# A change to a kernel

A Trainium2 kernel in Tile for eight cores. Each change is traced through the code before it is run; then its result is given, and at the end why.

## The inputs

From the reference program:

~~~python
kernel_name = 'mk_metaformer_d1_conv_nchw512_c7bd1d'
~~~

The reference program's inputs, by name, type and shape, before any split over the cores:

~~~text
x: bfloat16 [8, 512, 32, 32]
L0_conv_Wq: bfloat16 [512, 512]
L0_conv_bq: bfloat16 [512]
L0_conv_Wk: bfloat16 [512, 512]
L0_conv_bk: bfloat16 [512]
L0_conv_Wv: bfloat16 [512, 512]
L0_conv_bv: bfloat16 [512]
L0_conv_Wo: bfloat16 [512, 512]
L0_conv_bo: bfloat16 [512]
L0_ffn_Wa: bfloat16 [3, 160, 160]
L0_ffn_ba: bfloat16 [3, 160]
L0_ffn_Ws: bfloat16 [3, 160, 160]
L0_ffn_bs: bfloat16 [3, 160]
~~~

## The kernel

This version passes the check below.

~~~python
from concourse import bass, mybir
from concourse.kernels.custom_comms.operand import get_peer_info
from concourse.masks import make_identity
F32 = mybir.dt.float32
BF = mybir.dt.bfloat16
FP16 = mybir.dt.float16
I32 = mybir.dt.int32
AF = mybir.ActivationFunctionType
ALU = mybir.AluOpType
AX = mybir.AxisListType
ENG = mybir.EngineType
MAGIC = 12582912.0
RC_LO, RC_HI = 1e-25, 1e28
CORES = ("core_a", "core_b", "hbm")
CT_ORDER = [0, 2, 3, 1]
def input_shard_spec():
    return {"x": (CORES, None, None, None)}
def chip_cores(arm):
    by_rank = {}
    k = int(arm) - int(arm) % 8
    for p in range(8):
        other = type(arm)(k + p, n=512)
        by_rank[other.logical % 8] = other.pa
    return by_rank
def kernel(tc, ins, outs):
    nc = tc.nc
    with (
        tc.sbuf_pool(name="keep", bufs=1) as keep,
        tc.sbuf_pool(name="work", bufs=2) as work,
        tc.psum_pool(name="ps_s", bufs=2) as ps_s,
        tc.psum_pool(name="ps_o", bufs=2) as ps_o,
        tc.psum_pool(name="ps_m", bufs=2) as ps_m,
    ):
        every = [keep.tile([128, 7, 4, 512], BF, name=f"every{p}") for p in range(2)]
        early_cm = tc.sbuf_pool(name="early", bufs=1)
        with tc.collective(
            replica_groups=[list(range(8))], shared_outs=[e[:] for e in every], sems=6
        ) as cc:
            with tc.manual_schedule(engines={ENG.PE}):
                _body(tc, nc, ins, outs, keep, work, ps_s, ps_o, ps_m, every, cc, early_cm)
def _body(tc, nc, ins, outs, keep, work, ps_s, ps_o, ps_m, every, cc, early_cm):
    early = early_cm.__enter__()
    nc.scalar.preload_act_table_set("natural_log_exp_and_others")
    x = keep.tile([128, 4, 1024], BF, name="x")
    xd = ins["x"][0].rearrange("(t p) h w -> p t (h w)", p=128)
    for t in range(4):
        nc.sync.dma_start(out=x[:, t, :], in_=xd[:, t, :])
    wnat = {}
    for n in ("Wq", "Wk", "Wv", "Wo"):
        wnat[n] = (keep if n == "Wo" else early).tile([128, 4, 512], BF, name=f"nat{n}")
        if n == "Wo":
            continue
        nc.sync.dma_start(out=wnat[n][:], in_=ins["L0_conv_" + n][:, :].rearrange("(t p) c -> p t c", p=128))
    bq = keep.tile([128, 4], BF, name="bq")
    nc.gpsimd.dma_start(out=bq[:], in_=ins["L0_conv_bq"].rearrange("(t p) -> p t", p=128))
    brow = keep.tile([1, 2, 512], BF, name="brow")
    nc.gpsimd.dma_start(out=brow[:, 0, :], in_=ins["L0_conv_bv"].rearrange("(o c) -> o c", o=1))
    nc.gpsimd.dma_start(out=brow[:, 1, :], in_=ins["L0_conv_bo"].rearrange("(o c) -> o c", o=1))
    ident = keep.tile([128, 128], BF, name="ident")
    make_identity(nc, ident[:])
    ident16 = keep.tile([128, 128], FP16, name="ident16")
    nc.vector.tensor_copy(ident16[:], ident[:])
    mean_c = keep.tile([128, 1], BF, name="mean_c")
    nc.vector.memset(mean_c[:], 1.0 / 512)
    est_w = keep.tile([128, 128], BF, name="est_w")
    nc.vector.memset(est_w[:], -1.35 * 0.125 / 256)
    ones1 = keep.tile([1, 128], BF, name="ones1")
    nc.vector.memset(ones1[:], 1.0)
    ones_p = keep.tile([128, 1], BF, name="ones_p")
    nc.vector.memset(ones_p[:], 1.0)
    wT = {n: keep.tile([128, 4, 512], BF, name=f"t{n}") for n in ("Wq", "Wk", "Wv", "Wo")}
    def transpose_w(n, ct, on_act):
        if n != "Wo" and ct % 2 == 1:
            p = ps_o.tile([128, 4, 128], BF, name="p", tag="o")
        else:
            p = ps_m.tile([128, 4, 128], BF, name="p", tag="m")
        for ot in range(4):
            nc.tensor.transpose(p[:, ot, :], wnat[n][:, ot, 128 * ct:128 * ct + 128], ident[:])
        dst = wT[n][:, ct, :].rearrange("p (a b) -> p a b", a=4)
        if on_act:
            nc.scalar.activation(dst, p[:], AF.Copy)
        else:
            nc.vector.tensor_copy(dst, p[:])
    warm_src = keep.tile([128, 512], BF, name="warm_src")
    nc.vector.memset(warm_src[:], 0.0)
    def keep_warm(p, n):
        for i in range(n):
            nc.tensor.matmul(p, lhsT=warm_src[:, 0:128], rhs=warm_src[:], start=True, stop=True)
    def moments(sp, k0, n, veps, eps):
        nc.vector.tensor_tensor(out=veps, in0=sp[:, k0:k0 + n, 0], in1=sp[:, k0:k0 + n, 0], op=ALU.mult)
        nc.vector.tensor_tensor(out=veps, in0=sp[:, k0:k0 + n, 1], in1=veps, op=ALU.subtract)
        nc.vector.tensor_scalar(veps, veps, 0.0, eps, op0=ALU.max, op1=ALU.add)
    def repeat_rows(dst, rows, lo, n, width):
        for i in range(n):
            nc.tensor.matmul(dst[:, i // 4, 128 * (i % 4):128 * (i % 4) + 128],
                             lhsT=ident16[0:width, lo + i:lo + i + 1].to_broadcast([width, 128]), rhs=rows,
                             start=i % 4 == 0, stop=i % 4 == 3, skip_group_check=True)
    m_ps = ps_s.tile([128, 2, 512], F32, name="m_ps", tag="s")
    r_ps = ps_s.tile([128, 2, 512], F32, name="r_ps", tag="s")
    keep_warm(r_ps[:, 0, :], 6)
    xsq = early.tile([128, 4, 1024], BF, name="xsq")
    for t in range(4):
        nc.vector.tensor_tensor(out=xsq[:, t, :], in0=x[:, t, :], in1=x[:, t, :], op=ALU.mult)
    xn = keep.tile([128, 4, 1024], FP16, name="xn")
    sp_x = ps_o.tile([128, 8, 2], F32, name="sp_x", tag="o")
    for t in range(4):
        for w, src in enumerate((x, xsq)):
            for k in range(8):
                nc.tensor.matmul(sp_x[:, k, w:w + 1], lhsT=src[:, t, 128 * k:128 * k + 128], rhs=mean_c[:],
                                 start=t == 0 and w == 0 and k == 0, stop=t == 3 and w == 1 and k == 7, skip_group_check=True)
        if t < 3:
            keep_warm(r_ps[:, 0, :], 2)
    mv_x = early.tile([128, 8, 2], F32, name="mv_x")
    nc.vector.tensor_copy(mv_x[:], sp_x[:])
    veps_x = early.tile([128, 8], F32, name="veps_x")
    moments(mv_x, 0, 8, veps_x[:], 1e-6)
    mr_x = early.tile([128, 16], FP16, name="mr_x")
    nc.vector.tensor_copy(mr_x[:, 0:8], mv_x[:, :, 0])
    nc.scalar.activation(veps_x[:], veps_x[:], AF.Ln)
    nc.scalar.activation(mr_x[:, 8:16], veps_x[:], AF.Exp, scale=-0.5)
    for ct in range(2):
        transpose_w("Wq", ct, False)
    rows_ps = ps_o.tile([16, 128], FP16, name="rows_ps", tag="o")
    nc.tensor.transpose(rows_ps[:], mr_x[:], ident16[:])
    rows_x = early.tile([16, 128], FP16, name="rows_x")
    nc.vector.tensor_copy(rows_x[:], rows_ps[:])
    m16 = early.tile([128, 2, 64, 8], FP16, name="m16")
    r16 = early.tile([128, 2, 64, 8], FP16, name="r16")
    def by_par(ap):
        return ap.rearrange("p (cl par e) -> p par cl e", par=2, e=8)
    def normalize_x(par):
        for dst, src in ((m16, m_ps), (r16, r_ps)):
            nc.scalar.activation(dst[:, par], by_par(src[:].rearrange("p a b -> p (a b)"))[:, par], AF.Copy)
        for t in range(4):
            eng = nc.gpsimd if t == 3 else nc.vector
            xc = early.tile([128, 64, 8], FP16, name="xc", bufs=4)
            eng.tensor_tensor(out=xc[:], in0=by_par(x[:, t, :])[:, par], in1=m16[:, par], op=ALU.subtract)
            eng.tensor_tensor(out=xn[:, t, 512 * par:512 * par + 512].rearrange("p (a b) -> p a b", b=8), in0=xc[:], in1=r16[:, par],
                              op=ALU.mult)
    bv_rep = keep.tile([128, 512], F32, name="bv_rep")
    bo_rep = keep.tile([128, 512], F32, name="bo_rep")
    xb = keep.tile([128, 4, 1024], BF, name="xb")
    def bias_rows(i):
        p = ps_m.tile([128, 512], F32, name="p", tag="m")
        nc.tensor.matmul(p[:], lhsT=ones1[:], rhs=brow[:, i, :], start=True, stop=True)
        nc.scalar.activation((bv_rep, bo_rep)[i][:], p[:], AF.Copy)
        if i == 1:
            for t in range(4):
                for n in range(2):
                    nc.gpsimd.tensor_tensor(out=xb[:, t, 512 * n:512 * n + 512], in0=x[:, t, 512 * n:512 * n + 512],
                                            in1=bo_rep[:], op=ALU.add)
    qT = [keep.tile([128, 2048], FP16, name=f"qT{par}") for par in range(2)]
    kT = keep.tile([128, 4096], FP16, name="kT")
    v = keep.tile([128, 8, 8, 65], BF, name="v")
    nc.gpsimd.memset(v[:, :, :, 64:65], 1.0)
    def project_q(hp, par, on_act=False):
        p = ps_m.tile([128, 512], F32, name="p", tag="m")
        for t in range(4):
            nc.tensor.matmul(p[:], lhsT=wT["Wq"][:, t, 128 * hp:128 * hp + 128], rhs=xn[:, t, 512 * par:512 * par + 512],
                             start=t == 0, stop=t == 3)
        src = p[:].rearrange("p (cl a j) -> p cl a j", a=2, j=4)
        dst = qT[par][:, 512 * hp:512 * hp + 512].rearrange("p (a cl j) -> p cl a j", a=2, j=4)
        if on_act:
            nc.scalar.activation(dst, src, AF.Identity, bias=bq[:, hp:hp + 1])
        else:
            nc.vector.tensor_scalar(dst, src, bq[:, hp:hp + 1], None, op0=ALU.add)
    def project_k(hp, n, on_act=False):
        p = ps_m.tile([128, 512], F32, name="p", tag="m")
        for t in range(4):
            nc.tensor.matmul(p[:], lhsT=wT["Wk"][:, t, 128 * hp:128 * hp + 128], rhs=xn[:, t, 512 * n:512 * n + 512],
                             start=t == 0, stop=t == 3)
        if on_act:
            nc.scalar.activation(kT[:, 1024 * hp + 512 * n:1024 * hp + 512 * n + 512], p[:], AF.Copy)
        else:
            nc.vector.tensor_copy(kT[:, 1024 * hp + 512 * n:1024 * hp + 512 * n + 512], p[:])
    def project_v(kt):
        p = ps_m.tile([128, 512], F32, name="p", tag="m")
        for t in range(4):
            nc.tensor.matmul(p[:], lhsT=xn[:, t, 128 * kt:128 * kt + 128], rhs=wT["Wv"][:, t, :], start=t == 0, stop=t == 3)
        nc.vector.tensor_tensor(out=v[:, kt, :, 0:64], in0=p[:].rearrange("p (h d) -> p h d", h=8),
                                in1=bv_rep[:].rearrange("p (h d) -> p h d", h=8), op=ALU.add)
    shift = [keep.tile([128, 1], F32, name=f"shift{h}") for h in range(4)]
    rm = [keep.tile([128, 2], BF, name=f"rm{h}") for h in range(4)]
    def estimate_a(hp):
        for h in range(2):
            rows = slice(64 * h, 64 * h + 64)
            p = ps_m.tile([128, 128], F32, name="p", tag="m")
            nc.tensor.matmul(p[:], lhsT=qT[0][rows, 512 * hp:512 * hp + 512:4], rhs=kT[rows, 1024 * hp:1024 * hp + 512:4],
                             start=True, stop=True)
            nc.vector.tensor_reduce(rm[hp][:, h:h + 1], p[:], axis=AX.X, op=ALU.max)
    def estimate_b(hp):
        p2 = ps_m.tile([128, 1], F32, name="p2", tag="m")
        for h in range(2):
            nc.tensor.matmul(p2[:], lhsT=est_w[:], rhs=rm[hp][:, h:h + 1], start=h == 0, stop=h == 1)
        nc.vector.tensor_copy(shift[hp][:], p2[:])
    oT = [keep.tile([128, 2048], BF, name=f"oT{par}") for par in range(2)]
    rc_all = keep.tile([128, 8, 8], F32, name="rc_all")
    on_of = {}
    def normalize(par, hp, h, o):
        if h == 0:
            on_of[par, hp] = work.tile([128, 2, 2, 2, 64], BF, name="on")
        on = on_of[par, hp]
        ov = o[:, 0:260].rearrange("p (t e) -> p t e", e=65)
        rc = rc_all[:, 4 * par + hp, 4 * h:4 * h + 4]
        nc.vector.reciprocal(rc, ov[:, :, 64])
        nc.vector.tensor_tensor(
            out=on[:, h].rearrange("p c j d -> p j c d"),
            in0=ov[:, :, 0:64].rearrange("p (j c) d -> p j c d", j=2),
            in1=rc.rearrange("p (j c) -> p j c", j=2).unsqueeze(3).to_broadcast([128, 2, 2, 64]),
            op=ALU.mult)
    def transpose_o(par, hp):
        on = on_of[par, hp]
        p = ps_m.tile([128, 4, 128], BF, name="p", tag="m")
        for h in range(2):
            for c in range(2):
                nc.tensor.transpose(p[:, 2 * h + c, :], on[:, h, c].rearrange("p j d -> p (j d)"), ident[:])
        nc.vector.tensor_copy(oT[par][:, 512 * hp:512 * hp + 512], p[:].rearrange("p a b -> p (a b)"))
    def scores(par, hp, kt):
        s = ps_s.tile([128, 2, 512], F32, name="s", tag="s")
        for h in range(2):
            nc.tensor.matmul(s[:, h, :], lhsT=kT[64 * h:64 * h + 64, 1024 * hp + 128 * kt:1024 * hp + 128 * kt + 128],
                             rhs=qT[par][64 * h:64 * h + 64, 512 * hp:512 * hp + 512], start=True, stop=True)
        pt = work.tile([128, 2, 512], BF, name="pt", bufs=4)
        nc.scalar.activation(pt[:], s[:], AF.Exp, bias=shift[hp][:], scale=0.125)
        return pt
    def values(o, hp, h, kt, pt):
        for t in range(4):
            nc.tensor.matmul(o[:, 65 * t:65 * t + 65], lhsT=pt[:, h, 128 * t:128 * t + 128],
                             rhs=v[:, kt, 2 * hp + h, :], start=kt == 0 and t == 0, stop=kt == 7 and t == 3,
                             skip_group_check=True)
    def attention(groups, fillers, before):
        pts = {}
        o = {}
        for i in range(len(groups) + 1):
            for f in before.get(i, ()):
                f()
            if i < len(groups):
                par, hp, kt = groups[i]
                pts[i] = [scores(par, hp, kt), scores(par, hp, kt + 1)]
            fill = list(fillers.get(i, ()))
            half = len(fill) // 2 if i < len(groups) else 0
            for f in fill[:half]:
                f()
            if i > 0:
                par, hp, kt = groups[i - 1]
                for h in range(2):
                    if kt == 0:
                        o[h] = ps_o.tile([128, 512], F32, name="o", tag="o")
                    for d in range(2):
                        values(o[h], hp, h, kt + d, pts[i - 1][d])
                    if kt == 6:
                        normalize(par, hp, h, o[h])
            for f in fill[half:]:
                f()
    flag = [keep.tile([1, 1], I32, name=f"flag{par}") for par in range(2)]
    def check_sums(par):
        rcs = rc_all[:, 4 * par:4 * par + 4, :]
        inside = work.tile([128, 4, 8], F32, name="inside")
        nc.vector.tensor_scalar(inside[:], rcs, RC_LO, RC_HI, op0=ALU.max, op1=ALU.min)
        nc.vector.tensor_tensor(out=inside[:], in0=inside[:], in1=rcs, op=ALU.is_equal)
        low = work.tile([128, 1], BF, name="low")
        nc.vector.tensor_reduce(low[:], inside[:].rearrange("p a b -> p (a b)"), axis=AX.X, op=ALU.min)
        n_ok = ps_m.tile([1, 1], F32, name="n_ok", tag="m")
        nc.tensor.matmul(n_ok[:], lhsT=low[:], rhs=ones_p[:], start=True, stop=True)
        nc.vector.tensor_scalar(flag[par][:], n_ok[:], 127.5, None, op0=ALU.is_lt)
    def attention_by_row_max(par, scratch, scratch2):
        pr, ptx = scratch[:, 0:2, :], scratch[:, 2:4, :].rearrange("p a (b c) -> p (a b) c", c=128)
        ks, qs = scratch2[:, 0:2, :].bitcast(FP16), scratch2[:, 2, 0:128].bitcast(FP16)
        vf = v[:].rearrange("p k h e -> p k (h e)")
        s = st["idle"] if par == 1 else ps_s.tile([128, 2, 512], F32, name="s", tag="s")
        with tc.For_i(0, 4, 1) as hp, tc.For_i(0, 2, 1) as c:
            on = work.tile([128, 2, 128], BF, name="onx", bufs=1)
            nc.vector.tensor_copy(ks, kT[:, bass.ds(hp * 1024, 1024)].rearrange("p (a b) -> p a b", a=2))
            with tc.For_i(0, 2, 1) as a:
                nc.vector.tensor_copy(qs, qT[par][:, bass.ds(hp * 512 + c * 128 + a * 256, 128)])
                for h in range(2):
                    rows = slice(64 * h, 64 * h + 64)
                    for n in range(2):
                        nc.tensor.matmul(s[:, n, :], lhsT=qs[rows, :], rhs=ks[rows, n, :], start=True, stop=True)
                    top = work.tile([128, 1], F32, name="top")
                    nc.vector.tensor_reduce(top[:], s[:].rearrange("p a b -> p (a b)"), axis=AX.X, op=ALU.max)
                    nc.vector.tensor_scalar(top[:], top[:], -0.125, None, op0=ALU.mult)
                    nc.scalar.activation(pr, s[:], AF.Exp, bias=top[:], scale=0.125)
                    p = ps_m.tile([128, 8, 128], BF, name="p", tag="m")
                    for kt in range(8):
                        nc.tensor.transpose(p[:, kt, :], pr[:, kt // 4, 128 * (kt % 4):128 * (kt % 4) + 128], ident[:])
                    nc.vector.tensor_copy(ptx, p[:])
                    o = ps_m.tile([128, 65], F32, name="o", tag="m")
                    for kt in range(8):
                        nc.tensor.matmul(o[:], lhsT=ptx[:, kt, :], rhs=vf[:, kt, bass.ds(hp * 130 + 65 * h, 65)],
                                         start=kt == 0, stop=kt == 7)
                    rc = work.tile([128, 1], F32, name="rc")
                    nc.vector.reciprocal(rc[:], o[:, 64:65])
                    nc.vector.tensor_scalar(on[:, h, bass.ds(a * 64, 64)], o[:, 0:64], rc[:], None, op0=ALU.mult)
            p = ps_m.tile([128, 2, 128], BF, name="p", tag="m")
            for h in range(2):
                nc.tensor.transpose(p[:, h, :], on[:, h, :], ident[:])
                nc.vector.tensor_copy(oT[par][:, bass.ds(hp * 512 + c * 128 + 256 * h, 128)], p[:, h, :])
    nat1 = keep.tile([128, 3, 128], BF, name="nat1")
    nat2 = keep.tile([128, 3, 384], BF, name="nat2")
    nat3 = keep.tile([4, 384], BF, name="nat3")
    w1T = keep.tile([128, 3, 128], BF, name="w1T")
    w2T = keep.tile([128, 3, 3, 128], BF, name="w2T")
    w3T = keep.tile([128, 3, 4], BF, name="w3T")
    for tl in (nat1, nat2, nat3):
        nc.gpsimd.memset(tl[:], 0.0)
    for i, (wn, bn) in enumerate((("Wa", "ba"), ("Ws", "bs"))):
        w, b = ins["L0_ffn_" + wn], ins["L0_ffn_" + bn]
        col = lambda l, lo, hi: b[l, lo:hi].rearrange("(p o) -> p o", o=1)
        r = 256 + 32 * i
        q = nc.sync
        q.dma_start(out=nat1[:, i, 0:37], in_=w[0, 0:128, 0:37])
        q.dma_start(out=nat1[:, i, 37:38], in_=col(0, 0, 128))
        q.dma_start(out=nat1[32 * i:32 * i + 32, 2, 0:37], in_=w[0, 128:160, 0:37])
        q.dma_start(out=nat1[32 * i:32 * i + 32, 2, 37:38], in_=col(0, 128, 160))
        q.dma_start(out=nat2[:, i, 128 * i:128 * i + 128], in_=w[1, 0:128, 0:128])
        q.dma_start(out=nat2[:, i, r:r + 32], in_=w[1, 0:128, 128:160])
        q.dma_start(out=nat2[:, i, 320:321], in_=col(1, 0, 128))
        q.dma_start(out=nat2[32 * i:32 * i + 32, 2, 128 * i:128 * i + 128], in_=w[1, 128:160, 0:128])
        q.dma_start(out=nat2[32 * i:32 * i + 32, 2, r:r + 32], in_=w[1, 128:160, 128:160])
        q.dma_start(out=nat2[32 * i:32 * i + 32, 2, 320:321], in_=col(1, 128, 160))
        q.dma_start(out=nat3[2 * i:2 * i + 2, 128 * i:128 * i + 128], in_=w[2, 100:102, 0:128])
        q.dma_start(out=nat3[2 * i:2 * i + 2, r:r + 32], in_=w[2, 100:102, 128:160])
        q.dma_start(out=nat3[2 * i:2 * i + 2, 320:321], in_=col(2, 100, 102))
    nc.gpsimd.memset(nat1[64:65, 2, 37:38], 1.0)
    nc.gpsimd.memset(nat2[64:65, 2, 320:321], 1.0)
    for t in range(4):
        for a in range(2):
            nc.sync.dma_start(out=wnat["Wo"][:, t, :].rearrange("p (j a d) -> p j a d", a=2, j=4)[:, :, a],
                              in_=ins["L0_conv_Wo"][128 * t:128 * t + 128, 256 * a:256 * a + 256].rearrange("p (j d) -> p j d", j=4))
    def double_nat1():
        for i in range(3):
            nc.gpsimd.tensor_copy(nat1[:, i, 64:102], nat1[:, i, 0:38])
    def ffn_weights(u):
        p = ps_m.tile([128, 3, 128], BF, name="p", tag="m")
        if u == 0:
            for i in range(3):
                nc.tensor.transpose(p[:, i, :], nat1[:, i, :], ident[:])
            nc.vector.tensor_copy(w1T[:], p[:])
        elif u < 4:
            for ot in range(3):
                nc.tensor.transpose(p[:, ot, :], nat2[:, ot, 128 * (u - 1):128 * u], ident[:])
            nc.vector.tensor_copy(w2T[:, u - 1], p[:])
        else:
            for i in range(3):
                nc.tensor.transpose(p[:, i, 0:4], nat3[:, 128 * i:128 * i + 128], ident[0:4, 0:4])
            nc.vector.tensor_copy(w3T[:], p[:, :, 0:4])
    pw = keep.tile([128, 4, 16], BF, name="pw")
    iota = keep.tile([128, 16], F32, name="iota")
    for i in range(16):
        nc.gpsimd.memset(pw[:, :, i:i + 1], 16.0 - i)
        nc.gpsimd.memset(iota[:, i:i + 1], MAGIC + i)
    def project_out(par, hp):
        p = ps_m.tile([128, 512], F32, name="p", tag="m")
        for j in range(4):
            nc.tensor.matmul(p[:], lhsT=oT[par][:, 512 * hp + j:512 * hp + 512:4], rhs=wT["Wo"][:, j, :],
                             start=j == 0, stop=j == 3)
        nc.vector.tensor_tensor(out=tt[par][:, hp, :], in0=p[:], in1=xb[:, hp, 512 * par:512 * par + 512], op=ALU.add)
        eng = nc.vector if par == 1 and hp == 3 else nc.gpsimd
        eng.tensor_tensor(out=tsq[par][:, hp, :], in0=tt[par][:, hp, :], in1=tt[par][:, hp, :], op=ALU.mult)
    st = {}
    def small_psum(par, shape, dt, name):
        if par == 1:
            return ps_o.tile(shape, dt, name=name, tag="o")
        return ps_m.tile(shape, dt, name=name, tag="m")
    def first_tile(par):
        p = ps_m.tile([128, 4, 128], BF, name="p", tag="m")
        for k in range(4):
            nc.tensor.transpose(p[:, k, :], tt[par][:, 0, 128 * k:128 * k + 128], ident[:])
        nc.vector.tensor_copy(tT[par][:], p[:])
    def token_stats(par, hps):
        if ("sp", par) not in st:
            if par == 1:
                st["sp", par] = ps_s.tile([128, 4, 2], F32, name="sp", tag="s")
            else:
                st["sp", par] = ps_m.tile([128, 4, 2], F32, name="sp", tag="m")
        sp = st["sp", par]
        for hp in hps:
            for w, src in enumerate((tt[par], tsq[par])):
                for k in range(4):
                    nc.tensor.matmul(sp[:, k, w:w + 1], lhsT=src[:, hp, 128 * k:128 * k + 128], rhs=mean_c[:],
                                     start=hp == 0 and w == 0 and k == 0, stop=hp == 3 and w == 1 and k == 3, skip_group_check=True)
    def token_norm(par):
        mv = late.tile([128, 4, 2], F32, name="mv")
        nc.vector.tensor_copy(mv[:], st["sp", par][:])
        veps = late.tile([128, 4], F32, name="veps")
        moments(mv, 0, 4, veps[:], 1e-5)
        rs = late.tile([128, 4], F32, name="rs")
        nc.scalar.activation(rs[:], veps[:], AF.Ln)
        nc.scalar.activation(rs[:], rs[:], AF.Exp, scale=-0.5)
        th = late.tile([128, 4], F32, name="th")
        nc.vector.tensor_tensor(out=th[:], in0=veps[:], in1=rs[:], op=ALU.mult)
        nc.vector.scalar_tensor_tensor(out=th[:], in0=th[:], scalar=0.5, in1=mv[:, :, 0], op0=ALU.mult, op1=ALU.add)
        rw = late.tile([128, 8], FP16, name="rw")
        nc.vector.tensor_scalar(rw[:, 0:4], rs[:], 1.0, None, op0=ALU.add)
        mr = late.tile([128, 4], F32, name="mrt")
        nc.vector.tensor_tensor(out=mr[:], in0=mv[:, :, 0], in1=rs[:], op=ALU.mult)
        nc.vector.tensor_scalar(rw[:, 4:8], mr[:], -60000.0, 60000.0, op0=ALU.max, op1=ALU.min)
        st["mv"], st["rs"], st["th"], st["rw"] = mv, rs, th, rw
    def features(par):
        mv, rs, th, t0 = st["mv"], st["rs"], st["th"], tT[par]
        wt = late.tile([128, 4, 64], BF, name="wt")
        for k in range(4):
            nc.vector.scalar_tensor_tensor(out=wt[:, k, :], in0=t0[:, k, 16:80], scalar=th[:, k:k + 1],
                                           in1=pw[:].rearrange("p g i -> p (g i)"), op0=ALU.is_gt, op1=ALU.mult)
        top = late.tile([128, 4, 4], F32, name="top4")
        nc.vector.tensor_reduce(top[:].rearrange("p k (s b) -> p k b s", b=2),
                                wt[:].rearrange("p k (b s i) -> p k b s i", b=2, i=16), axis=AX.X, op=ALU.max)
        nib = late.tile([128, 4, 4], F32, name="nib")
        nc.vector.tensor_scalar(nib[:], top[:], -1.0, 16.0, op0=ALU.mult, op1=ALU.add)
        fv = st["feat", par][:].rearrange("p k (s c) -> p k s c", s=2)
        fks = st["feat", par][:].rearrange("p k (s c) -> p (k s) c", s=2)
        pairs = "p k (s b) -> p (k s) b"
        nc.vector.scalar_tensor_tensor(out=fks[:, :, 0:2], in0=top[:].rearrange(pairs, b=2), scalar=0.0,
                                       in1=nib[:].rearrange(pairs, b=2), op0=ALU.is_gt, op1=ALU.mult)
        xv = late.tile([128, 4, 2], F32, name="xv")
        nc.vector.tensor_tensor(out=xv[:], in0=t0[:, :, 105:107], in1=mv[:, :, 0:1].to_broadcast([128, 4, 2]), op=ALU.subtract)
        nc.vector.tensor_tensor(out=fv[:, :, :, 35:37], in0=xv[:].unsqueeze(2).to_broadcast([128, 4, 2, 2]),
                                in1=rs[:].unsqueeze(2).unsqueeze(3).to_broadcast([128, 4, 2, 2]), op=ALU.mult)
    def empty_features(par):
        feat = late.tile([128, 4, 128], BF, name="feat", bufs=1)
        nc.gpsimd.memset(feat[:], 0.0)
        nc.gpsimd.memset(feat[:, :, 37:38], 1.0)
        nc.gpsimd.memset(feat[:, :, 101:102], 1.0)
        st["feat", par] = feat
    def norm_rows(par):
        p = small_psum(par, [8, 128], FP16, "p")
        nc.tensor.transpose(p[:], st["rw"][:], ident16[:])
        rows = late.tile([8, 128], FP16, name="rows")
        nc.scalar.activation(rows[:], p[:], AF.Copy)
        r1 = late.tile([128, 512], FP16, name="r1")
        mr = late.tile([128, 512], FP16, name="mr2")
        for i, dst in enumerate((r1, mr)):
            pb = ps_m.tile([128, 1, 512], F32, name="pb", tag="m")
            repeat_rows(pb, rows[:], 4 * i, 4, 8)
            nc.scalar.activation(dst[:], pb[:, 0, :], AF.Copy)
        st["r1"], st["mr"] = r1, mr
    def results(par):
        r1, mr = st["r1"], st["mr"]
        for slot, ct in enumerate(CT_ORDER):
            eng = nc.gpsimd if slot == 3 else nc.vector
            c2 = late.tile([128, 512], BF, name="c2", bufs=2)
            eng.tensor_tensor(out=c2[:], in0=tt[par][:, ct, :], in1=r1[:], op=ALU.mult)
            eng.tensor_tensor(out=fin[par][:, slot, :], in0=c2[:], in1=mr[:], op=ALU.subtract)
    def hidden(par):
        feat = st["feat", par]
        pT = small_psum(par, [128, 4, 128], BF, "pT")
        for k in range(4):
            nc.tensor.transpose(pT[:, k, :], feat[:, k, :], ident[:])
        fT = late.tile([128, 512], BF, name="fT")
        nc.vector.tensor_copy(fT[:].rearrange("p (a b) -> p a b", a=4), pT[:])
        f = late.tile([128, 4, 3], F32, name="f")
        nc.vector.tensor_tensor(out=f[:], in0=tT[par][:, :, 0:3], in1=st["th"][:].unsqueeze(2).to_broadcast([128, 4, 3]), op=ALU.is_gt)
        msk = late.tile([128, 4, 2], F32, name="msk")
        tmp = late.tile([128, 4], F32, name="tmp")
        nc.vector.tensor_tensor(out=msk[:, :, 0], in0=f[:, :, 0], in1=f[:, :, 1], op=ALU.mult)
        nc.vector.tensor_tensor(out=tmp[:], in0=f[:, :, 0], in1=msk[:, :, 0], op=ALU.subtract)
        nc.vector.tensor_tensor(out=msk[:, :, 1], in0=tmp[:], in1=f[:, :, 2], op=ALU.mult)
        act1 = late.tile([128, 4], F32, name="act1")
        nc.vector.tensor_tensor(out=act1[:], in0=msk[:, :, 0], in1=msk[:, :, 1], op=ALU.add)
        act2 = late.tile([128, 4], F32, name="act2")
        nc.vector.tensor_scalar(act2[:], act1[:], 2.0, None, op0=ALU.mult)
        yield
        h1 = late.tile([128, 3, 2, 512], BF, name="h1")
        h2 = late.tile([128, 3, 2, 512], BF, name="h2")
        def relu(dst, src, k):
            if k % 2 == 0:
                nc.scalar.activation(dst, src, AF.Relu)
            else:
                nc.vector.tensor_scalar(dst, src, 0.0, None, op0=ALU.max)
        def hid_psum(s):
            if par == 1 and s == 1:
                return ps_o.tile([128, 512], F32, name="ph", tag="o")[:]
            return ps_m.tile([128, 512], F32, name="ph", tag="m")[:]
        for o in range(3):
            ph = [hid_psum(s) for s in range(2)]
            for s in range(2):
                nc.tensor.matmul(ph[s], lhsT=w1T[64 * s:64 * s + 64, o, :], rhs=fT[64 * s:64 * s + 64, :], start=True, stop=True)
            for s in range(2):
                relu(h1[:, o, s, :], ph[s], s)
            yield
        for o in range(3):
            dts = [(0, 2), (1, 2), (0, 1, 2)][o]
            for s in range(2):
                ph = hid_psum(s)
                for d in dts:
                    nc.tensor.matmul(ph, lhsT=w2T[:, d, o, :], rhs=h1[:, d, s, :], start=d == dts[0], stop=d == dts[-1])
                relu(h2[:, o, s, :], ph, s)
                yield
        py = small_psum(par, [128, 4, 2, 4], F32, "py")
        for k in range(4):
            for s in range(2):
                for d in range(3):
                    nc.tensor.matmul(py[:, k, s, :], lhsT=h2[:, d, s, 128 * k:128 * k + 128], rhs=w3T[:, d, :],
                                     start=k == 0 and s == 0 and d == 0, stop=k == 3 and s == 1 and d == 2, skip_group_check=True)
        ya = late.tile([128, 2, 4, 2, 2], F32, name="ya")
        for n in range(2):
            nc.vector.tensor_tensor(out=ya[:, n], in0=py[:, :, :, 2 * n:2 * n + 2],
                                    in1=msk[:, :, n].unsqueeze(2).unsqueeze(3).to_broadcast([128, 4, 2, 2]), op=ALU.mult)
        y = late.tile([128, 4, 2, 2], F32, name="y")
        nc.vector.tensor_tensor(out=y[:], in0=ya[:, 0], in1=ya[:, 1], op=ALU.add)
        rr = late.tile([128, 4, 2], F32, name="rr")
        nc.vector.tensor_scalar(rr[:], y[:, :, :, 0], 0.0, 15.0, op0=ALU.max, op1=ALU.min)
        rm_ = late.tile([128, 4, 2], F32, name="rm_")
        nc.vector.tensor_scalar(rm_[:], rr[:], MAGIC, None, op0=ALU.add)
        oh = late.tile([128, 4, 33], BF, name="oh")
        eq = late.tile([128, 4, 2, 16], F32, name="eq")
        nc.vector.tensor_tensor(out=eq[:], in0=rm_[:].unsqueeze(3).to_broadcast([128, 4, 2, 16]),
                                in1=iota[:].unsqueeze(1).unsqueeze(1).to_broadcast([128, 4, 2, 16]), op=ALU.is_equal)
        nc.vector.tensor_tensor(out=oh[:, :, 0:32], in0=eq[:].rearrange("p k s i -> p k (s i)"),
                                in1=act2[:].unsqueeze(2).to_broadcast([128, 4, 32]), op=ALU.mult)
        nc.vector.scalar_tensor_tensor(out=oh[:, :, 32], in0=y[:, :, 1, 1], scalar=0.5, in1=act1[:], op0=ALU.is_gt, op1=ALU.mult)
        yield
        pO = small_psum(par, [33, 4, 128], BF, "pO")
        for k in range(4):
            nc.tensor.transpose(pO[:, k, :], oh[:, k, :], ident[:])
        f1 = fin[par][0:33, 3, :]
        nc.vector.tensor_tensor(out=f1, in0=pO[:].rearrange("p a b -> p (a b)"), in1=f1, op=ALU.add)
    out_d = outs[0].rearrange("b (t p) h w -> p b t (h w)", p=128)
    PIECES = [[(0, 2, 0, 128)], [(2, 3, 0, 128), (3, 4, 33, 128)], [(3, 4, 0, 33)]]
    def send(par, parts):
        for arm in tc.SwitchCoreId([ENG.Pool, ENG.SP]):
            r = arm.logical % 8
            cores = chip_cores(arm)
            if r == 0 and par == 0 and 0 in parts:
                cc.wait_entry_barrier(synchronizes=[e[:] for e in every])
            for part in parts:
                sem = cc.sems[3 * par + part]
                if r != 0:
                    info = get_peer_info(arm.pa, cores[0])
                    for lo, hi, p0, p1 in PIECES[part]:
                        cc.remote_dma(every[par][p0:p1, r - 1, lo:hi, :], fin[par][p0:p1, lo:hi, :], remote_sem=sem,
                                      pid=info.peer_pid, routing_id=info.peer_routing_id, dma_engine_mask=info.peer_dma_mask)
                    continue
                cols = slice(512 * par, 512 * par + 512)
                for lo, hi, p0, p1 in PIECES[part]:
                    for slot in range(lo, hi):
                        nc.sync.dma_start(out=out_d[p0:p1, 0, CT_ORDER[slot], cols], in_=fin[par][p0:p1, slot, :])
                n_sem = sum(bin(get_peer_info(cores[q], arm.pa).peer_dma_mask).count("1") for q in range(1, 8))
                cc.wait_inc(sem, n_sem * len(PIECES[part]), acquire=[every[par][p0:p1, :, lo:hi, :] for lo, hi, p0, p1 in PIECES[part]])
                for lo, hi, p0, p1 in PIECES[part]:
                    for slot in range(lo, hi):
                        nc.sync.dma_start(out=out_d[p0:p1, 1:8, CT_ORDER[slot], cols], in_=every[par][p0:p1, :, slot, :])
    def later(f, *args):
        return lambda: f(*args)
    def add(i, *f):
        fillers[i].append(later(*f))
    def mend(par):
        again = nc.values_load(flag[par][:], min_val=0, max_val=1)
        with tc.If(again == 1):
            attention_by_row_max(par, tsq[1], tt[1])
            if par == 1:
                for hp in range(4):
                    project_out(1, hp)
                first_tile(1)
                token_stats(1, range(4))
    repeat_rows(m_ps, rows_x[:], 0, 8, 16)
    repeat_rows(r_ps, rows_x[:], 8, 8, 16)
    for ct in range(2, 4):
        transpose_w("Wq", ct, True)
    normalize_x(0)
    for ct in range(4):
        transpose_w("Wk", ct, True)
    for ct in range(4):
        transpose_w("Wv", ct, True)
    project_k(0, 0, True)
    project_q(0, 0, False)
    normalize_x(1)
    bias_rows(0)
    estimate_a(0)
    project_v(0)
    estimate_b(0)
    project_v(1)
    early_cm.__exit__(None, None, None)
    late_cm = tc.sbuf_pool(name="late", bufs=1, reuse_waits="tile")
    late = late_cm.__enter__()
    tt = [late.tile([128, 4, 512], BF, name=f"t{par}") for par in range(2)]
    tsq = [late.tile([128, 4, 512], BF, name=f"tsq{par}") for par in range(2)]
    fin = [late.tile([128, 4, 512], BF, name=f"fin{par}") for par in range(2)]
    tT = [late.tile([128, 4, 128], BF, name=f"tT{par}") for par in range(2)]
    groups = [(par, hp, kt) for par in range(2) for hp in range(4) for kt in range(0, 8, 2)]
    fillers = {i: [] for i in range(len(groups) + 1)}
    add(0, project_v, 2)
    add(0, project_v, 3)
    add(0, project_k, 0, 1)
    add(1, project_v, 4)
    add(1, project_v, 5)
    add(2, project_v, 6)
    add(2, project_v, 7)
    add(2, project_q, 1, 0)
    add(3, project_k, 1, 0)
    add(3, estimate_a, 1)
    add(3, estimate_b, 1)
    add(4, project_k, 1, 1)
    add(4, bias_rows, 1)
    add(6, double_nat1)
    for hp in (2, 3):
        g = 4 * hp - 4
        add(g + 1, project_q, hp, 0)
        add(g + 2, project_k, hp, 0)
        add(g + 3, estimate_a, hp)
        add(g + 3, estimate_b, hp)
        add(g + 4, project_k, hp, 1)
    add(13, project_q, 0, 1)
    for j in range(4):
        add(11 + j, transpose_w, "Wo", j, False)
    for u in range(5):
        add(13 + u // 2, ffn_weights, u)
    for par in range(2):
        for hp in range(4):
            g = 16 * par + 4 * hp + 5
            if g <= len(groups):
                fillers[g].insert(0, later(transpose_o, par, hp))
    add(17, check_sums, 0)
    before = {18: [later(mend, 0)]}
    add(17, project_q, 1, 1)
    add(18, project_out, 0, 0)
    add(18, project_out, 0, 1)
    add(19, project_out, 0, 2)
    add(19, project_out, 0, 3)
    add(20, first_tile, 0)
    add(20, empty_features, 0)
    add(20, token_stats, 0, range(4))
    add(20, token_norm, 0)
    add(20, project_q, 2, 1)
    add(21, features, 0)
    add(21, norm_rows, 0)
    add(21, results, 0)
    hid0 = hidden(0)
    step0 = lambda: next(hid0, None)
    for g in (22, 23, 24, 24, 25, 25, 26, 27, 27, 28, 29, 30):
        add(g, step0)
    add(22, project_out, 1, 0)
    add(23, project_q, 3, 1)
    add(24, send, 0, (0, 1))
    add(26, project_out, 1, 1)
    add(28, first_tile, 1)
    add(30, empty_features, 1)
    add(30, project_out, 1, 2)
    add(31, send, 0, (2,))
    add(32, token_stats, 1, range(3))
    attention(groups, fillers, before)
    st["idle"] = ps_s.tile([128, 2, 512], F32, name="idle", tag="s")
    idle = st["idle"][:, 0, :]
    transpose_o(1, 3)
    keep_warm(idle, 2)
    project_out(1, 3)
    check_sums(1)
    keep_warm(idle, 3)
    token_stats(1, (3,))
    mend(1)
    keep_warm(idle, 6)
    token_norm(1)
    features(1)
    norm_rows(1)
    keep_warm(idle, 3)
    results(1)
    hid1 = hidden(1)
    next(hid1)
    keep_warm(idle, 2)
    for _ in hid1:
        pass
    send(1, (0, 1, 2))
    late_cm.__exit__(None, None, None)
~~~

## The check

Each version is built for the chip and then run in the instruction-level simulator with its race detector on. The run must end, and the outputs must be finite and agree with the reference within bounds. A version can fail by a data race, a semaphore race, a deadlock, NaN or inf, wrong values, a read of memory that it has not written, or a refusal by the build. The simulator fills memory that was never written with NaN and refuses most reads of bytes that still belong to an earlier tile. Tile gives a tile its slot at its first write; tiles of one tag take their slots in the order in which the code first writes them, while other ready work may be reordered; a deadlock over slots is found when the kernel is built. The race detector takes semaphore waits and drains, with what follows from them, as order. Queue order serves between TensorE's matmuls and transposes, except in the row-tile case below; on another engine it does not order a compute instruction's write after an earlier compute instruction's read, whatever the distance. It also counts as data races, when nothing orders them, two engines on one PSUM bank and 32-partition quadrant, reads included; two matmuls from different row tiles of one tiling mode into one bank and quadrant; and two Pool instructions in which different Q7 cores both read or both write the same 16 partitions, the cores being counted from each operand's start partition. A wait on an engine's compute instruction covers its earlier compute instructions. Most reads of SBUF or PSUM bytes last written under another tensor's name are refused, padding included.

## Change 1, to the kernel above

~~~diff
--- before.py
+++ after.py
@@ -34,7 +34,7 @@
         every = [keep.tile([128, 7, 4, 512], BF, name=f"every{p}") for p in range(2)]
         early_cm = tc.sbuf_pool(name="early", bufs=1)
         with tc.collective(
-            replica_groups=[list(range(8))], shared_outs=[e[:] for e in every], sems=6
+            replica_groups=[list(range(8))], shared_outs=[e[:] for e in every], sems=8
         ) as cc:
             with tc.manual_schedule(engines={ENG.PE}):
                 _body(tc, nc, ins, outs, keep, work, ps_s, ps_o, ps_m, every, cc, early_cm)
@@ -70,7 +70,7 @@
     nc.vector.memset(ones_p[:], 1.0)
     wT = {n: keep.tile([128, 4, 512], BF, name=f"t{n}") for n in ("Wq", "Wk", "Wv", "Wo")}
     def transpose_w(n, ct, on_act):
-        if n != "Wo" and ct % 2 == 1:
+        if n == "Wv" and ct % 2 == 1:
             p = ps_o.tile([128, 4, 128], BF, name="p", tag="o")
         else:
             p = ps_m.tile([128, 4, 128], BF, name="p", tag="m")
@@ -108,8 +108,8 @@
             for k in range(8):
                 nc.tensor.matmul(sp_x[:, k, w:w + 1], lhsT=src[:, t, 128 * k:128 * k + 128], rhs=mean_c[:],
                                  start=t == 0 and w == 0 and k == 0, stop=t == 3 and w == 1 and k == 7, skip_group_check=True)
-        if t < 3:
-            keep_warm(r_ps[:, 0, :], 2)
+        if t < 2:
+            keep_warm(r_ps[:, 0, :], 1)
     mv_x = early.tile([128, 8, 2], F32, name="mv_x")
     nc.vector.tensor_copy(mv_x[:], sp_x[:])
     veps_x = early.tile([128, 8], F32, name="veps_x")
@@ -118,8 +118,9 @@
     nc.vector.tensor_copy(mr_x[:, 0:8], mv_x[:, :, 0])
     nc.scalar.activation(veps_x[:], veps_x[:], AF.Ln)
     nc.scalar.activation(mr_x[:, 8:16], veps_x[:], AF.Exp, scale=-0.5)
-    for ct in range(2):
-        transpose_w("Wq", ct, False)
+    for ct in range(4):
+        transpose_w("Wq", ct, ct % 2 == 0)
+    transpose_w("Wk", 0, False)
     rows_ps = ps_o.tile([16, 128], FP16, name="rows_ps", tag="o")
     nc.tensor.transpose(rows_ps[:], mr_x[:], ident16[:])
     rows_x = early.tile([16, 128], FP16, name="rows_x")
@@ -128,9 +129,13 @@
     r16 = early.tile([128, 2, 64, 8], FP16, name="r16")
     def by_par(ap):
         return ap.rearrange("p (cl par e) -> p par cl e", par=2, e=8)
+    def rows_out(dst, src, par, on_act):
+        dst, src = dst[:, par], by_par(src[:].rearrange("p a b -> p (a b)"))[:, par]
+        if on_act:
+            nc.scalar.activation(dst, src, AF.Copy)
+        else:
+            nc.vector.tensor_copy(dst, src)
     def normalize_x(par):
-        for dst, src in ((m16, m_ps), (r16, r_ps)):
-            nc.scalar.activation(dst[:, par], by_par(src[:].rearrange("p a b -> p (a b)"))[:, par], AF.Copy)
         for t in range(4):
             eng = nc.gpsimd if t == 3 else nc.vector
             xc = early.tile([128, 64, 8], FP16, name="xc", bufs=4)
@@ -173,8 +178,11 @@
             nc.scalar.activation(kT[:, 1024 * hp + 512 * n:1024 * hp + 512 * n + 512], p[:], AF.Copy)
         else:
             nc.vector.tensor_copy(kT[:, 1024 * hp + 512 * n:1024 * hp + 512 * n + 512], p[:])
-    def project_v(kt):
-        p = ps_m.tile([128, 512], F32, name="p", tag="m")
+    def project_v(kt, early_on=False):
+        if early_on:
+            p = ps_o.tile([128, 512], F32, name="p", tag="o")
+        else:
+            p = ps_m.tile([128, 512], F32, name="p", tag="m")
         for t in range(4):
             nc.tensor.matmul(p[:], lhsT=xn[:, t, 128 * kt:128 * kt + 128], rhs=wT["Wv"][:, t, :], start=t == 0, stop=t == 3)
         nc.vector.tensor_tensor(out=v[:, kt, :, 0:64], in0=p[:].rearrange("p (h d) -> p h d", h=8),
@@ -237,9 +245,7 @@
             if i < len(groups):
                 par, hp, kt = groups[i]
                 pts[i] = [scores(par, hp, kt), scores(par, hp, kt + 1)]
-            fill = list(fillers.get(i, ()))
-            half = len(fill) // 2 if i < len(groups) else 0
-            for f in fill[:half]:
+            for f in fillers[i][0]:
                 f()
             if i > 0:
                 par, hp, kt = groups[i - 1]
@@ -250,7 +256,7 @@
                         values(o[h], hp, h, kt + d, pts[i - 1][d])
                     if kt == 6:
                         normalize(par, hp, h, o[h])
-            for f in fill[half:]:
+            for f in fillers[i][1]:
                 f()
     flag = [keep.tile([1, 1], I32, name=f"flag{par}") for par in range(2)]
     def check_sums(par):
@@ -350,15 +356,19 @@
     for i in range(16):
         nc.gpsimd.memset(pw[:, :, i:i + 1], 16.0 - i)
         nc.gpsimd.memset(iota[:, i:i + 1], MAGIC + i)
-    def project_out(par, hp):
+    st = {}
+    def project_mm(par, hp):
         p = ps_m.tile([128, 512], F32, name="p", tag="m")
         for j in range(4):
             nc.tensor.matmul(p[:], lhsT=oT[par][:, 512 * hp + j:512 * hp + 512:4], rhs=wT["Wo"][:, j, :],
                              start=j == 0, stop=j == 3)
+        return p
+    def project_add(par, hp, p):
         nc.vector.tensor_tensor(out=tt[par][:, hp, :], in0=p[:], in1=xb[:, hp, 512 * par:512 * par + 512], op=ALU.add)
         eng = nc.vector if par == 1 and hp == 3 else nc.gpsimd
         eng.tensor_tensor(out=tsq[par][:, hp, :], in0=tt[par][:, hp, :], in1=tt[par][:, hp, :], op=ALU.mult)
-    st = {}
+    def project_out(par, hp):
+        project_add(par, hp, project_mm(par, hp))
     def small_psum(par, shape, dt, name):
         if par == 1:
             return ps_o.tile(shape, dt, name=name, tag="o")
@@ -435,20 +445,19 @@
             repeat_rows(pb, rows[:], 4 * i, 4, 8)
             nc.scalar.activation(dst[:], pb[:, 0, :], AF.Copy)
         st["r1"], st["mr"] = r1, mr
-    def results(par):
+    def results(par, slots):
         r1, mr = st["r1"], st["mr"]
-        for slot, ct in enumerate(CT_ORDER):
-            eng = nc.gpsimd if slot == 3 else nc.vector
+        for slot in slots:
             c2 = late.tile([128, 512], BF, name="c2", bufs=2)
-            eng.tensor_tensor(out=c2[:], in0=tt[par][:, ct, :], in1=r1[:], op=ALU.mult)
-            eng.tensor_tensor(out=fin[par][:, slot, :], in0=c2[:], in1=mr[:], op=ALU.subtract)
+            nc.vector.tensor_tensor(out=c2[:], in0=tt[par][:, CT_ORDER[slot], :], in1=r1[:], op=ALU.mult)
+            nc.vector.tensor_tensor(out=fin[par][:, slot, :], in0=c2[:], in1=mr[:], op=ALU.subtract)
     def hidden(par):
         feat = st["feat", par]
         pT = small_psum(par, [128, 4, 128], BF, "pT")
         for k in range(4):
             nc.tensor.transpose(pT[:, k, :], feat[:, k, :], ident[:])
         fT = late.tile([128, 512], BF, name="fT")
-        nc.vector.tensor_copy(fT[:].rearrange("p (a b) -> p a b", a=4), pT[:])
+        nc.scalar.activation(fT[:].rearrange("p (a b) -> p a b", a=4), pT[:], AF.Copy)
         f = late.tile([128, 4, 3], F32, name="f")
         nc.vector.tensor_tensor(out=f[:], in0=tT[par][:, :, 0:3], in1=st["th"][:].unsqueeze(2).to_broadcast([128, 4, 3]), op=ALU.is_gt)
         msk = late.tile([128, 4, 2], F32, name="msk")
@@ -472,7 +481,7 @@
             if par == 1 and s == 1:
                 return ps_o.tile([128, 512], F32, name="ph", tag="o")[:]
             return ps_m.tile([128, 512], F32, name="ph", tag="m")[:]
-        for o in range(3):
+        for o in (0, 2, 1):
             ph = [hid_psum(s) for s in range(2)]
             for s in range(2):
                 nc.tensor.matmul(ph[s], lhsT=w1T[64 * s:64 * s + 64, o, :], rhs=fT[64 * s:64 * s + 64, :], start=True, stop=True)
@@ -485,7 +494,7 @@
                 ph = hid_psum(s)
                 for d in dts:
                     nc.tensor.matmul(ph, lhsT=w2T[:, d, o, :], rhs=h1[:, d, s, :], start=d == dts[0], stop=d == dts[-1])
-                relu(h2[:, o, s, :], ph, s)
+                relu(h2[:, o, s, :], ph, s if o < 2 else 1 - s)
                 yield
         py = small_psum(par, [128, 4, 2, 4], F32, "py")
         for k in range(4):
@@ -517,7 +526,7 @@
         f1 = fin[par][0:33, 3, :]
         nc.vector.tensor_tensor(out=f1, in0=pO[:].rearrange("p a b -> p (a b)"), in1=f1, op=ALU.add)
     out_d = outs[0].rearrange("b (t p) h w -> p b t (h w)", p=128)
-    PIECES = [[(0, 2, 0, 128)], [(2, 3, 0, 128), (3, 4, 33, 128)], [(3, 4, 0, 33)]]
+    PIECES = [[(0, 1, 0, 128)], [(1, 2, 0, 128)], [(2, 3, 0, 128), (3, 4, 33, 128)], [(3, 4, 0, 33)]]
     def send(par, parts):
         for arm in tc.SwitchCoreId([ENG.Pool, ENG.SP]):
             r = arm.logical % 8
@@ -525,7 +534,7 @@
             if r == 0 and par == 0 and 0 in parts:
                 cc.wait_entry_barrier(synchronizes=[e[:] for e in every])
             for part in parts:
-                sem = cc.sems[3 * par + part]
+                sem = cc.sems[4 * par + part]
                 if r != 0:
                     info = get_peer_info(arm.pa, cores[0])
                     for lo, hi, p0, p1 in PIECES[part]:
@@ -543,11 +552,13 @@
                         nc.sync.dma_start(out=out_d[p0:p1, 1:8, CT_ORDER[slot], cols], in_=every[par][p0:p1, :, slot, :])
     def later(f, *args):
         return lambda: f(*args)
-    def add(i, *f):
-        fillers[i].append(later(*f))
+    bad = {}
+    def read_flag(par):
+        bad[par] = nc.values_load(flag[par][:], min_val=0, max_val=1)
     def mend(par):
-        again = nc.values_load(flag[par][:], min_val=0, max_val=1)
-        with tc.If(again == 1):
+        if par not in bad:
+            read_flag(par)
+        with tc.If(bad[par] == 1):
             attention_by_row_max(par, tsq[1], tt[1])
             if par == 1:
                 for hp in range(4):
@@ -556,21 +567,23 @@
                 token_stats(1, range(4))
     repeat_rows(m_ps, rows_x[:], 0, 8, 16)
     repeat_rows(r_ps, rows_x[:], 8, 8, 16)
-    for ct in range(2, 4):
-        transpose_w("Wq", ct, True)
+    rows_out(m16, m_ps, 0, True)
+    rows_out(r16, r_ps, 0, True)
     normalize_x(0)
-    for ct in range(4):
-        transpose_w("Wk", ct, True)
+    for ct in range(1, 4):
+        transpose_w("Wk", ct, ct > 1)
+    rows_out(m16, m_ps, 1, True)
+    rows_out(r16, r_ps, 1, True)
     for ct in range(4):
         transpose_w("Wv", ct, True)
+    bias_rows(0)
+    normalize_x(1)
     project_k(0, 0, True)
-    project_q(0, 0, False)
-    normalize_x(1)
-    bias_rows(0)
+    project_q(0, 0, True)
+    project_v(0, True)
     estimate_a(0)
-    project_v(0)
+    project_v(1, True)
     estimate_b(0)
-    project_v(1)
     early_cm.__exit__(None, None, None)
     late_cm = tc.sbuf_pool(name="late", bufs=1, reuse_waits="tile")
     late = late_cm.__enter__()
@@ -579,74 +592,74 @@
     fin = [late.tile([128, 4, 512], BF, name=f"fin{par}") for par in range(2)]
     tT = [late.tile([128, 4, 128], BF, name=f"tT{par}") for par in range(2)]
     groups = [(par, hp, kt) for par in range(2) for hp in range(4) for kt in range(0, 8, 2)]
-    fillers = {i: [] for i in range(len(groups) + 1)}
-    add(0, project_v, 2)
-    add(0, project_v, 3)
-    add(0, project_k, 0, 1)
-    add(1, project_v, 4)
-    add(1, project_v, 5)
-    add(2, project_v, 6)
-    add(2, project_v, 7)
-    add(2, project_q, 1, 0)
-    add(3, project_k, 1, 0)
-    add(3, estimate_a, 1)
-    add(3, estimate_b, 1)
-    add(4, project_k, 1, 1)
-    add(4, bias_rows, 1)
-    add(6, double_nat1)
+    fillers = {i: ([], []) for i in range(len(groups) + 1)}
+    def pre(i, f, *args):
+        fillers[i][0].append(later(f, *args))
+    def post(i, f, *args):
+        fillers[i][1].append(later(f, *args))
+    post(0, project_k, 0, 1)
+    for i in range(3):
+        pre(i + 1, project_v, 2 * i + 2)
+        post(i + 1, project_v, 2 * i + 3)
+    post(2, project_q, 1, 0)
+    post(3, project_k, 1, 0)
+    post(3, estimate_a, 1)
+    pre(4, estimate_b, 1)
+    post(4, project_k, 1, 1)
+    post(4, bias_rows, 1)
+    post(6, double_nat1)
     for hp in (2, 3):
         g = 4 * hp - 4
-        add(g + 1, project_q, hp, 0)
-        add(g + 2, project_k, hp, 0)
-        add(g + 3, estimate_a, hp)
-        add(g + 3, estimate_b, hp)
-        add(g + 4, project_k, hp, 1)
-    add(13, project_q, 0, 1)
+        post(g + 1, project_q, hp, 0)
+        post(g + 2, project_k, hp, 0)
+        pre(g + 3, estimate_a, hp)
+        post(g + 3, estimate_b, hp)
+        post(g + 4, project_k, hp, 1)
+    for hp, g in enumerate((7, 11, 15, 23)):
+        post(g, project_q, hp, 1)
     for j in range(4):
-        add(11 + j, transpose_w, "Wo", j, False)
+        post(11 + j, transpose_w, "Wo", j, False)
     for u in range(5):
-        add(13 + u // 2, ffn_weights, u)
+        post(13 + u // 2, ffn_weights, u)
     for par in range(2):
         for hp in range(4):
             g = 16 * par + 4 * hp + 5
             if g <= len(groups):
-                fillers[g].insert(0, later(transpose_o, par, hp))
-    add(17, check_sums, 0)
+                pre(g, transpose_o, par, hp)
+    post(17, check_sums, 0)
     before = {18: [later(mend, 0)]}
-    add(17, project_q, 1, 1)
-    add(18, project_out, 0, 0)
-    add(18, project_out, 0, 1)
-    add(19, project_out, 0, 2)
-    add(19, project_out, 0, 3)
-    add(20, first_tile, 0)
-    add(20, empty_features, 0)
-    add(20, token_stats, 0, range(4))
-    add(20, token_norm, 0)
-    add(20, project_q, 2, 1)
-    add(21, features, 0)
-    add(21, norm_rows, 0)
-    add(21, results, 0)
+    for hp in range(4):
+        post(18 + hp // 2, project_out, 0, hp)
+    pre(20, first_tile, 0)
+    post(20, token_stats, 0, range(4))
+    post(20, token_norm, 0)
+    post(20, empty_features, 0)
+    post(21, features, 0)
+    post(22, project_out, 1, 0)
+    post(22, norm_rows, 0)
+    post(22, results, 0, range(4))
     hid0 = hidden(0)
     step0 = lambda: next(hid0, None)
-    for g in (22, 23, 24, 24, 25, 25, 26, 27, 27, 28, 29, 30):
-        add(g, step0)
-    add(22, project_out, 1, 0)
-    add(23, project_q, 3, 1)
-    add(24, send, 0, (0, 1))
-    add(26, project_out, 1, 1)
-    add(28, first_tile, 1)
-    add(30, empty_features, 1)
-    add(30, project_out, 1, 2)
-    add(31, send, 0, (2,))
-    add(32, token_stats, 1, range(3))
+    for g, f in ((23, pre), (24, pre), (24, post), (25, post), (26, pre), (26, post), (27, pre), (27, post), (28, pre), (28, post),
+                 (29, post), (31, pre)):
+        f(g, step0)
+    post(24, send, 0, (0, 1, 2))
+    post(25, project_out, 1, 1)
+    post(28, first_tile, 1)
+    post(30, project_out, 1, 2)
+    post(30, empty_features, 1)
+    post(31, send, 0, (3,))
+    pre(32, token_stats, 1, range(3))
     attention(groups, fillers, before)
     st["idle"] = ps_s.tile([128, 2, 512], F32, name="idle", tag="s")
     idle = st["idle"][:, 0, :]
     transpose_o(1, 3)
+    keep_warm(idle, 1)
+    check_sums(1)
+    p = project_mm(1, 3)
+    read_flag(1)
+    project_add(1, 3, p)
     keep_warm(idle, 2)
-    project_out(1, 3)
-    check_sums(1)
-    keep_warm(idle, 3)
     token_stats(1, (3,))
     mend(1)
     keep_warm(idle, 6)
@@ -654,11 +667,14 @@
     features(1)
     norm_rows(1)
     keep_warm(idle, 3)
-    results(1)
+    results(1, range(3))
     hid1 = hidden(1)
     next(hid1)
     keep_warm(idle, 2)
+    for i in range(3):
+        next(hid1)
+    results(1, (3,))
     for _ in hid1:
         pass
-    send(1, (0, 1, 2))
+    send(1, (0, 1, 2, 3))
     late_cm.__exit__(None, None, None)
~~~

### Trace

1. The diff, in order:
- `sems=6` becomes 8, and `sem = cc.sems[4 * par + part]`; `PIECES` has four parts.
- `transpose_w`: only odd `Wv` tiles use `ps_o`; the rest use `ps_m`.
- `keep_warm` during the x statistics is shortened.
- All four `Wq` tiles and `Wk` 0 are transposed before `rows_ps`.
- `rows_out` takes the `m_ps`/`r_ps` copies out of `normalize_x`.
- `project_v(kt, early_on)` may use tag "o".
- `attention` runs `fillers[i][0]` before the values and `fillers[i][1]` after.
- `project_out` is split into `project_mm` and `project_add`.
- `results(par, slots)` runs on Vector only; `fT` is copied on Scalar; the hidden order and relu engines change.
- `read_flag` is split from `mend`.
- The prologue order, the filler table and the tail change.

2. Semaphores. Indices run from 0 (par 0, part 0) to 4 + 3 = 7, and `sems=8` covers them. Parts cover slots 0, 1, 2, rows 33..127 of slot 3, then rows 0..32 of slot 3: all of `fin`, each once. The wait count is `n_sem * len(PIECES[part])`; part 2 has two pieces and each sender issues two remote DMAs. `send(0, (0, 1, 2))` holds part 0, so the entry barrier still precedes the first acquire. This closes.

3. Prologue PSUM. Tag "m" has two banks: for the weight transposes, `Wq` 0..3, `Wk` 0, then `Wk` 1..3, and `Wv` 0 and 2. Each is written by PE and emptied by one copy that needs no later PE work. Tag "o": `sp_x`, `rows_ps`, `Wv` 1 and 3, `project_v` 0 and 1, then attention's `o`. Every holder is emptied by Scalar or Vector before reuse. `m_ps` and `r_ps` hold both "s" slots until `rows_out(..., 1, True)`, which is written before the first `scores`. No cycle appears.

4. Who writes `m16` and `r16` before `normalize_x`? `rows_out(m16, m_ps, 0, True)` and the `r16` line stand before `normalize_x(0)`; the `par` 1 pair stands before `normalize_x(1)`. The shapes are [128, 64, 8] on both sides, as in the removed lines. `bias_rows(0)` fills `bv_rep` before `project_v(0, True)`. `project_k(0, 0)` and `project_q(0, 0)` precede `estimate_a(0)`, which reads `kT` columns 0..511 only. `estimate_b(0)` fills `shift[0]` before attention starts. This closes.

5. The attention loop by hand. For each `i` the order is `before`, then `pts[i] = [scores(par, hp, kt), scores(par, hp, kt + 1)]`, then `for f in fillers[i][0]`, then the values of group `i - 1`, then `fillers[i][1]`. So a "pre" filler of `i` comes after the scores of `i`. Groups 0..3 are (0, 0, kt 0, 2, 4, 6), group 4 is (0, 1, 0), and group 16 is (1, 0, 0).

6. `v` in the first trips. At `i` = 1 the values use tiles 0 and 1 from the prologue. `pre(1)` and `post(1)` make 2 and 3 for `i` = 2; 4 and 5 arrive at 2 for `i` = 3; 6 and 7 arrive at 3 for `i` = 4. `project_k(0, 1)` at post 0 serves group 2, where kt = 4. These close.

7. What do the scores of group 4 need? `qT[0]` columns of hp 1 come from `post(2, project_q, 1, 0)`, and `kT` from `post(3, project_k, 1, 0)`. The third operand is in `nc.scalar.activation(pt[:], s[:], AF.Exp, bias=shift[hp][:], scale=0.125)`, namely `shift[1]`. Its writer is `nc.vector.tensor_copy(shift[hp][:], p2[:])` inside `estimate_b(1)`. Is that before group 4's scores?

8. The table has `post(3, estimate_a, 1)` and `pre(4, estimate_b, 1)`. At `i` = 4 both `scores(0, 1, 0)` and `scores(0, 1, 1)` are emitted first, and only then the pre list with `estimate_b(1)`. The removed line was `add(3, estimate_b, 1)`, one trip earlier. No other line writes `shift[1]` in between: `shift` tiles are created by `keep.tile` and have no memset. So two Exp activations read `shift[1]` as bias with no earlier writer in program order.

9. Could reordering save it? Tile's dependencies follow the traced accesses: the later write is a write after these reads, so it must come after them. PE is also in manual order, so the `est_w` matmul feeding the copy follows the score matmuls. The fault therefore holds on every schedule. `shift[1]` is its own `keep` tile, so its bytes were never written under that name when Scalar reads them.

10. The other estimates. For hp 2, g = 4: `project_k(2, 0)` at post 6, `estimate_a` at pre 7, `estimate_b` at post 7, scores at 8. For hp 3: pre 11 and post 11, scores at 12. Both are in time. Only hp 1 is late.

11. Later fillers. `project_q(hp, 1)` at 7, 11, 15, 23 serves groups 16, 20, 24, 28. `transpose_o` at pre 5, 9, ... follows `normalize` at 4, 8, .... `hidden(0)` has 11 yields and needs 12 calls; the list holds 12, the last at pre 31, before `post(31, send, 0, (3,))`. `results(0)` at post 22 precedes the send at post 24.

12. Tail. `project_mm(1, 3)` holds one "m" bank through `read_flag(1)`; the `n_ok` matmul behind the flag is already earlier on PE, so the load can finish. `mend(1)` finds `bad[1]` set. `results(1, (3,))` precedes the last step of `hid1`, which adds to `fin[1]` slot 3. `fT` on Scalar reads PSUM and writes SBUF, which the Trainium skill's PSUM page allows.

13. Weighing. One fault is certain: at `i` = 4 the Exp bias `shift[1]` is read before its first write. Its first effect should be a refused read of unwritten memory; NaN in `pt` would be a consequence of the same read. The forecast is a failure by reading memory never written.

Verdict before the run: it reads memory that it has not written, or goes out of bounds (chance of passing: 3 in 100).

### Result

The version read memory that it had not written, or went out of bounds.

~~~text
concourse.bass_interp.WorkerFailure: Worker process crashed during simulation: 1 (exit code 1), 2 (exit code 1), 3 (exit code 1), 4 (exit code 1), 5 (exit code 1), 6 (exit code 1), 7 (exit code 1), 8 (exit code 1)
Worker 1 raised RuntimeError: Attempt to read data for sbuf tensor shift1_294 (id: 42) accessed memory that's uninitialized
(The other workers' errors are in this exception's `raised`, and on stderr.)
~~~

## Trying a fix

Step 8 found this fault: the refused tensor `shift1_294` (id 42) is `shift[1]`, the Exp bias in `scores(0, 1, 0)`, emitted at trip 4 before `pre(4, estimate_b, 1)`. The write belongs in trip 3, after `estimate_a(1)`; step 10 clears hp 2 and 3.

~~~diff
--- before.py
+++ after.py
@@ -605,5 +605,5 @@
     post(3, project_k, 1, 0)
     post(3, estimate_a, 1)
-    pre(4, estimate_b, 1)
+    post(3, estimate_b, 1)
     post(4, project_k, 1, 1)
     post(4, bias_rows, 1)
~~~

The post list of trip 3 now runs `project_v(7)`, `project_k(1, 0)`, `estimate_a(1)`, then `estimate_b(1)`, so `rm[1]` is filled before it is read and `shift[1]` is written before the scores of group 4. The small `p2` tile takes a slot of tag "m" and its copy needs no later TensorE work, so no slot cycle appears. The remaining risk is a fault in the reordered fillers or the tail that the early stop hid; the other operands recounted there are all in time. Chance of passing: 89 in 100.

The patched version passed the check.

The pass confirms that `shift[1]` was the only fault the check finds; the patched version was not run on a chip. The patch cures the fault: the bias is now written in trip 3, before the scores of group 4. It gives up only the placing of `estimate_b(1)` between the scores and the values of trip 4; the rest of the change stays. Head pairs 2 and 3 need no such move.

## Why change 1 failed

The rule comes from the check and the message: most reads of SBUF bytes before a write under that tensor's name are refused, and a write placed later in the code cannot serve an earlier read. Before the change, `add(3, estimate_b, 1)` put the bias's writer one trip ahead of its first reader.

On a chip (not run) those two activations would use whatever bytes lay in that tile as bias, for key tiles 0 and 1 of head pair 1 with `par` 0 only. The other key tiles of that pair would use the estimate, so the softmax weights would in general be wrong. Only sums outside the range that `check_sums(0)` tests would raise the flag on which `mend(0)` computes the half again. This follows from the code.

The trace in hindsight. Step 8 decided it, and step 9 rightly adds that the later copy cannot move ahead of the reads. The pass bears out the timings of steps 10 and 11 for the other head pairs and for `hidden`. The patched version settles the other doubts as far as the simulator goes on the inputs of the check: the semaphore slots, the prologue banks and the tail. The trace named no second fault, and none showed.

To carry over. When a filler list is split into slots around a software-pipelined loop, check for each operand of every instruction that a trip emits ahead of its slots that its writer stands before that instruction in the code: ahead of the loop, in an earlier trip, or earlier in the same trip. A slot after that instruction in the same trip is too late.
